# A change to a kernel

A Trainium2 kernel in raw Bass. Each change is traced through the code before it is run; then its result is given, and at the end why.

## The inputs

From the reference program:

~~~python
kernel_name = 'mk_seq_preln_d4_jaxref_r8_07a5ff'
~~~

The reference program's inputs, by name, type and shape:

~~~text
L0_attn_x: float32 [16, 256, 128]
L0_attn_Wqkv: float32 [384, 128]
L0_attn_Wproj: float32 [128, 128]
L0_attn_bproj: float32 [128]
L0_ffn_w_gate: int32 [384, 128]
L0_ffn_w_up: int32 [384, 128]
L0_ffn_w_down: int32 [128, 384]
L1_attn_Wqkv: float32 [128, 384]
L1_attn_bqkv: float32 [384]
L1_attn_Wout: float32 [128, 128]
L1_attn_bout: float32 [128]
L1_ffn_router_w: float32 [16, 128]
L1_ffn_correction_bias: float32 [16]
L1_ffn_gate_w: float32 [16, 128, 32]
L1_ffn_up_w: float32 [16, 128, 32]
L1_ffn_down_w: float32 [16, 32, 128]
L1_ffn_shared_gate_w: float32 [256, 128]
L1_ffn_shared_up_w: float32 [256, 128]
L1_ffn_shared_down_w: float32 [128, 256]
L2_attn_in_proj_w: float32 [128, 128]
L2_attn_conv_w: float32 [128, 1, 4]
L2_attn_conv_b: float32 [128]
L2_attn_W_q: float32 [128, 128]
L2_attn_W_k: float32 [128, 128]
L2_attn_W_v: float32 [128, 128]
L2_attn_W_alpha: float32 [128, 128]
L2_attn_b_alpha: float32 [128]
L2_attn_W_beta: float32 [128, 128]
L2_attn_b_beta: float32 [128]
L2_attn_out_proj_w: float32 [128, 128]
L2_ffn_W1: float32 [512, 128]
L2_ffn_b1: float32 [512]
L2_ffn_W2: float32 [128, 512]
L2_ffn_b2: float32 [128]
L3_attn_Wr: float32 [128, 2]
L3_attn_br: float32 [2]
L3_attn_step_bias: float32 [3]
L3_attn_ln1_g: float32 [128]
L3_attn_ln1_b: float32 [128]
L3_attn_ln2_g: float32 [128]
L3_attn_ln2_b: float32 [128]
L3_attn_ls1: float32 [128]
L3_attn_ls2: float32 [128]
L3_attn_Wqkv: float32 [128, 384]
L3_attn_Wout: float32 [128, 128]
L3_attn_Wgate: float32 [128, 128]
L3_attn_Win_ssm: float32 [128, 256]
L3_attn_conv_w: float32 [128, 1, 4]
L3_attn_conv_b: float32 [128]
L3_attn_Wout_ssm: float32 [128, 128]
L3_attn_Wg: float32 [128, 8]
L3_attn_W1: float32 [8, 128, 256]
L3_attn_W2: float32 [8, 256, 128]
L3_attn_W3: float32 [8, 128, 256]
L3_ffn_router_kernel_DE: float32 [128, 8]
L3_ffn_kernel_gating_EDF: float32 [8, 128, 256]
L3_ffn_kernel_up_EDF: float32 [8, 128, 256]
L3_ffn_kernel_down_EFD: float32 [8, 256, 128]
~~~

## The kernel

This version passes the check below. Parts that the changes do not touch are left out, as marked.

~~~python
from contextlib import ExitStack
import numpy as np
import concourse.bass as bass
from concourse import mybir
F32 = mybir.dt.float32
F32R = mybir.dt.float32r
BF16 = mybir.dt.bfloat16
I32 = mybir.dt.int32
ALU = mybir.AluOpType
ACT = mybir.ActivationFunctionType
AX = mybir.AxisListType
P = 128
BATCH, T, C = 16, 256, 128
TILES = BATCH * T // P
BLK = 512
NBLK = BATCH * T // BLK
H, HD = 16, 8
LN_EPS = 1e-5
BIG = 1e30
ROWS, SORTED = BATCH * T, 2 * TILES + 7
PIECES = 12
# ... lines 22 to 38 left out
class Signal:
    def __init__(self, sem, per, base):
        self.sem, self.per, self.base = sem, per, base
    def at(self, it, k=None):
# ... lines 43 to 54 left out
class Kernel:
# ... lines 56 to 60 left out
        self.ps = ctx.enter_context(nc.psum_tensor("ps", [P, 8, 512], F32))
# ... lines 62 to 66 left out
        self.scr2 = self.sb("scr2", [P, 9728])
# ... lines 68 to 71 left out
        at = 4096
# ... lines 73 to 100 left out
    def signals(self, blocks, **per):
        found = {}
        for name, n in per.items():
            if name not in self.events:
                self.events[name] = [self.sem(name), 1 if name in PRIMED else 0]
            sem, base = self.events[name]
            found[name] = Signal(sem, n, base)
# ... lines 108 to 110 left out
        at, views = 0, {}
# ... lines 112 to 116 left out
    def carve(self, *shapes, base=None):
        out, at = [], 0
        base = self.scr if base is None else base
        for s in shapes:
            n = int(np.prod(s))
            v = base[:, at:at + n]
            if len(s) == 2:
                v = v.rearrange("p (a b) -> p a b", b=s[1])
            elif len(s) == 3:
                v = v.rearrange("p (a b c) -> p a b c", b=s[1], c=s[2])
            elif len(s) == 4:
                v = v.rearrange("p (a b c d) -> p a b c d", b=s[1], c=s[2], d=s[3])
            out.append(v)
            at += n
        assert at <= base.shape[1], (at, base.shape)
        return out
# ... lines 133 to 148 left out
class Norm:
    lag = ()
    def __init__(self, k, tiles, bank, router=None, tail_t=None, scale=None, shift=None, src=None, natural=None):
        self.k, self.J, self.bank, self.router, self.tail_t = k, tiles, bank, router, tail_t
        self.scale, self.shift, self.src, self.natural = scale, shift, src, natural
# ... lines 154 to 171 left out
    def normalise(self, dve, it):
        k = self.k
        dve.wait_ge(self.e["rstd_ready"].sem, self.e["rstd_ready"].at(it))
        if begun(it):
            dve.wait_ge(self.e["turned"].sem, self.e["turned"].at(it - 1))
# ... lines 177 to 190 left out
    def pool_keep(self, pool, it):
        k = self.k
        pool.wait_ge(self.e["xt_ready"].sem, self.e["xt_ready"].at(it))
        k.step(pool)
        pool.tensor_copy(k.XT[:, bass.ts(it, self.J * P)], self.tail_t).then_inc(self.e["kept"].sem, 1)
# ... lines 196 to 199 left out
    def pe(self, pe, it):
        k = self.k
        pe.wait_ge(self.e["xn_ready"].sem, self.e["xn_ready"].at(it))
        if begun(it):
            pe.wait_ge(self.e["xt_ready"].sem, self.e["xt_ready"].at(it - 1))
        for j in range(self.J):
            ins = pe.transpose(k.ps[:, self.bank, j * P:(j + 1) * P], self.out(it, j), k.w["const"]["ident"])
        ins.then_inc(self.e["turned"].sem, 1)
    def pe_route(self, pe, it):
        k = self.k
        pe.wait_ge(self.e["xt_ready"].sem, self.e["xt_ready"].at(it))
# ... lines 211 to 217 left out
    def act(self, act, it):
        k = self.k
        act.wait_ge(self.e["turned"].sem, self.e["turned"].at(it))
        src = k.ps[:, self.bank, 0:self.J * P]
        if self.router is not None:
            if begun(it) and self.natural is None:
                act.wait_ge(self.e["kept"].sem, self.e["kept"].at(it - 1))
# ... lines 225 to 229 left out
        if self.scale is None:
            act.activation(dst, src, ACT.Copy).then_inc(self.e["xt_ready"].sem, 1)
        else:
            act.activation(dst, src, ACT.Identity, bias=self.shift, scale=self.scale).then_inc(self.e["xt_ready"].sem, 1)
# ... lines 234 to 240 left out
class TwiceNorm(Norm):
    lag = (1, 1, 2)
    def __init__(self, k, bank, scale, shift, once):
        super().__init__(k, 4, bank, scale=scale, shift=shift)
        self.once = once
        self.mv2, self.vare2, self.rstd2, self.twice, self.var2 = k.carve((2, 4, 2), (2, 4), (2, 4), (2, 4), (4,),
                                                                          base=k.scr[:, 4000:4100])
# ... lines 248 to 270 left out
    def normalise(self, dve, it):
        k, h = self.k, it % 2
        dve.wait_ge(self.e["rstd_ready"].sem, self.e["rstd_ready"].at(it))
        if it:
            dve.wait_ge(self.e["turned"].sem, self.e["turned"].at(it - 1))
# ... lines 276 to 296 left out
class AheadNorm(Norm):
# ... lines 298 to 310 left out
    def normalise(self, dve, it):
        k, h = self.k, it % 2
        dve.wait_ge(self.e["rstd_ready"].sem, self.e["rstd_ready"].at(it))
        if it:
            dve.wait_ge(self.e["turned"].sem, self.e["turned"].at(it - 1))
# ... lines 316 to 356 left out
    k.add_phase(sp=sp, pool=pool, dve=dve, act=act, pe=pe)
def phase_linear_attention(k):
    nc, ps, w, cst = k.nc, k.ps, k.w["l0"], k.w["const"]
# ... lines 360 to 363 left out
        (512,), (512,), (512,), (512,), (2, 512), (4, 128), (4, 129), (2, 144), (4, 16), (4, 128), (512,), base=k.scr2)
# ... lines 365 to 370 left out
    def there(it):
        return 0 <= it < NBLK
    def wait(eng, name, it):
        if there(it):
            eng.wait_ge(e[name].sem, e[name].at(it))
# ... lines 376 to 387 left out
    def pe(pe):
# ... lines 389 to 408 left out
        def uses(b):
# ... lines 410 to 415 left out
            ins.then_inc(e["out_ready"].sem, 1)
        def turn(c):
            wait(pe, "norm_ready", c)
            if there(c - 2):
                pe.wait_ge(ln.e["xt_ready"].sem, ln.e["xt_ready"].at(c - 2))
            for j in range(4):
                ins = pe.transpose(ps[:, 6, j * P:(j + 1) * P], o[:, j, :], cst["ident"])
            ins.then_inc(e["o_turned"].sem, 1)
        def project(c):
            wait(pe, "oT_kept", c)
            wait(pe, "proj_read", c - 1)
            for j in range(4):
                ins = pe.matmul(ps[:, 7, j * P:(j + 1) * P], oT[:, j * P:(j + 1) * P], w["wproj"], start=True, stop=True)
            ins.then_inc(e["proj_ready"].sem, 1)
# ... lines 430 to 444 left out
    def act(act):
# ... lines 446 to 452 left out
        for it in range(NBLK + 3):
            if there(it):
                feature(it, eq, rq, ps[:, 0, :], "q_ready", "q_read", "phq_ready")
            if there(it - 2):
                wait(act, "o_turned", it - 2)
                wait(act, "proj_ready", it - 3)
                act.activation(oT, ps[:, 6, :], ACT.Copy).then_inc(e["oT_kept"].sem, 1)
            if there(it):
# ... lines 461 to 463 left out
                act.activation(vb[:, :, 0:128].rearrange("p (b t) c -> p b t c", b=2), kpart(128),
                               ACT.Copy).then_inc(e["v_ready"].sem, 1)
            if there(it - 3):
                ln.act(act, it - 3)
    def dve(dve):
        dve.wait_ge(k.arrive["l0"], 16)
        def features(a):
            wait(dve, "q_read", a)
            wait(dve, "out_ready", a - 2)
# ... lines 473 to 477 left out
        def blocks(b):
            wait(dve, "prod_ready", b)
            wait(dve, "out_ready", b - 1)
# ... lines 481 to 485 left out
        def divide(c):
            wait(dve, "out_ready", c)
# ... lines 488 to 553 left out
def phase_ffn(k, w, chunks, per_y, func=ACT.Silu, b1=None, routed=0, comb=None, finish=None, ln=None,
              pre=None, store=None, consts=None, begin=None, beside=None, opening=None):
    nc, ps = k.nc, k.ps
# ... lines 557 to 561 left out
    sil, hT, acc, hu, tmp = k.carve((2, 512), (2, 512), (4, 128), (512,), (4, 128))
    gate, up, down = w
    lag = ln.lag if ln else ()
    wide = k.region[:, 0:8 * BLK].rearrange("p (b c n) -> p b c n", b=2, c=4)
    read, normed, turned, routes = (1, 4, 6, 8) if outs > 1 else (-1, 1, 2, 4)
    def pe(pe):
        if pre:
            pre(pe)
        def gu(it, c):
            if c >= 2:
                pe.wait_ge(e["h_ready"].sem, e["h_ready"].at(it, c - 1))
            else:
                if begun(it):
                    pe.wait_ge(e["h_ready"].sem, e["h_ready"].at(it - 1, chunks - 1 + c))
# ... lines 576 to 586 left out
            ins.then_inc(e["gu_ready"].sem, 1)
            if c < routed:
                pe.wait_ge(e["widened"].sem, e["widened"].at(it, c + 1))
                for j in range(4):
                    ins = pe.matmul(ps[:, 6, j * P:(j + 1) * P], wide[:, it % 2, c, j * P:(j + 1) * P],
                                    k.w["const"]["ident"], start=True, stop=True)
                ins.then_inc(e["spread"].sem, 1)
        def dn(it, c):
            y = c // per_y
            pe.wait_ge(e["h_ready"].sem, e["h_ready"].at(it, c + 1))
# ... lines 597 to 602 left out
            for j in range(4):
                ins = pe.matmul(ps[:, 4 + y % 2, j * P:(j + 1) * P], hT[:, c % 2, j * P:(j + 1) * P],
                                down[:, c * P:(c + 1) * P], start=(c % per_y == 0 and j == 0),
                                stop=(c % per_y == per_y - 1), skip_group_check=True)
            ins.then_inc(e["down_done"].sem, 1)
        def body(it, late):
# ... lines 609 to 611 left out
            for c in range(2, chunks):
                gu(it, c)
                dn(it, c - 1)
                if c == turned:
# ... lines 616 to 636 left out
    def act(act):
        def one(it, c):
            act.wait_ge(e["gu_ready"].sem, e["gu_ready"].at(it, c + 1))
            if gated:
                if c >= 2:
                    act.wait_ge(e["h_ready"].sem, e["h_ready"].at(it, c - 1))
                else:
                    if begun(it):
                        act.wait_ge(e["h_ready"].sem, e["h_ready"].at(it - 1, chunks - 1 + c))
                act.activation(sil[:, c % 2, :], ps[:, 2 * (c % 2), :], func).then_inc(e["act_ready"].sem, 1)
            else:
# ... lines 648 to 652 left out
                act.activation(hT[:, c % 2, :], ps[:, 2 * (c % 2), :], func, bias=b1[:, c:c + 1]).then_inc(e["h_ready"].sem, 1)
        def body(it, late):
            one(it, 0)
            one(it, 1)
            for c in range(2, chunks):
                one(it, c)
                if c == turned:
# ... lines 660 to 675 left out
    def dve(dve):
# ... lines 677 to 687 left out
        def body(it, late):
            if read < 0:
                late(0)
            for c in range(chunks):
                if gated:
                    dve.wait_ge(e["act_ready"].sem, e["act_ready"].at(it, c + 1))
# ... lines 694 to 699 left out
                    if c < routed:
                        dve.tensor_tensor(hu, ps[:, s, :], sil[:, c % 2, :], ALU.mult)
                        dve.drain()
                        dve.wait_ge(e["spread"].sem, e["spread"].at(it, c + 1))
                        dve.tensor_tensor(hT[:, c % 2, :], ps[:, 6, :], hu, ALU.mult).then_inc(e["h_ready"].sem, 1)
                        dve.drain().then_inc(e["spread_read"].sem, 1)
                    else:
                        dve.tensor_tensor(hT[:, c % 2, :], ps[:, s, :], sil[:, c % 2, :],
                                          ALU.mult).then_inc(e["h_ready"].sem, 1)
# ... lines 709 to 782 left out
def phase_route_groups(k):
    w = k.w["l1f"]
    scores_ready = k.sem("scores_ready")
    score, sb, marked, hi, lo, best, least, beside, gs, d1, d2, d3, won, top8, total = k.carve(
# ... lines 787 to 790 left out
    def dve(dve):
        dve.wait_ge(k.arrive["l1f"], 16)
        dve.wait_ge(scores_ready, 1)
        dve.tensor_tensor(sb, score, row4(w["bias"], TILES), ALU.add)
# ... lines 795 to 854 left out
def attention_buffers(k):
    Vp, ob = k.carve((2, 8, 96), (512,), base=k.scr2[:, 6144:8704])
    wqk, wo, rd = k.carve((2, 128), (128,), (4, 8), base=k.scr2[:, 8960:9728])
    nf, bqk, bvc = k.carve((2, 4, 8), (2,), (1,), base=k.small[:, 384:480])
    return (Vp, ob, wqk, wo, rd, nf, bqk, bvc) + tuple(k.carve(
        (2, 4, 256), (2, 4, 256), (2, 4, 256), (2, 256), (2, 2, 4, 32), (2, 2, 128), base=k.scr_r))
class Opening:
    def __init__(self, pe, act, dve, sp):
        self.pe, self.act, self.dve, self.sp = pe, act, dve, sp
class AttentionConstants:
# ... lines 865 to 910 left out
    def dve(self, dve):
        k, w = self.k, self.w
        bvc, sel = attention_buffers(k)[7], attention_buffers(k)[13]
        code, prod = k.carve((8,), (128,), base=k.scr2[:, 9400:9728])
        rows_of = lambda at: k.w["const"]["ident"][:, at:at + 100:33]
# ... lines 916 to 919 left out
        dve.tensor_reduce(code[:, 4:5], k.w["const"]["ident"][:, 16:128:32], AX.X, ALU.add)
# ... lines 921 to 927 left out
        if self.biased:
            dve.wait_ge(k.arrive[self.name], 16)
            dve.tensor_tensor(prod, k.w["const"]["ident"], w["bv"], ALU.mult)
# ... lines 931 to 938 left out
def phase_attention(k, name, w, biased, causal, finish, ln, front, sort=None, spares=None):
    nc, ps, cst = k.nc, k.ps, k.w["const"]
# ... lines 941 to 944 left out
    PT, on, oT, tmp = k.carve((2, 4, 512), (2, 128), (256,), (2, 128), base=k.scr)
# ... lines 946 to 954 left out
    def here(c, half):
# ... lines 956 to 960 left out
    def heads_out(sp, c):
        for half in range(2):
# ... lines 963 to 966 left out
            sig = here(c, half)
# ... lines 968 to 973 left out
    def project(pe, c):
        x = k.XT[:, c * 256:c * 256 + 256]
        for n in range(2):
            ins = pe.matmul(both_heads(c, n), wqk[:, n, :], x, start=True, stop=True)
        ins.then_inc(e["qk_ready"].sem, 1)
    def high(act, c):
        act.wait_ge(e["qk_ready"].sem, e["qk_ready"].at(c))
        if has(c - 2):
            act.wait_ge(here(c, 0).sem, here(c, 0).at(c // 2 - 1))
            act.wait_ge(here(c, 1).sem, here(c, 1).at(c // 2 - 1))
        for n in range(2):
            act.activation(split[:, c % 2, 2 * n, :], both_heads(c, n), ACT.Identity,
                           bias=bqk[:, n:n + 1]).then_inc(e["qk_high"].sem, 1)
    def low(dve, c):
        if has(c - 2):
            dve.wait_ge(here(c, 0).sem, here(c, 0).at(c // 2 - 1))
            dve.wait_ge(here(c, 1).sem, here(c, 1).at(c // 2 - 1))
# ... lines 991 to 1034 left out
    def pe(pe):
        pe.wait_ge(k.arrive["mask"], 16)
        pe.wait_ge(k.arrive["l1f"], 16)
        def turned_scores(b, s, turn):
            g, x, half, par = s // 2, s % 2, s // 4, b % 2
            pair = (2 * x, 2 * x + 1)
            if turn == 0:
# ... lines 1042 to 1047 left out
            if turn in (1, 2):
                kt = turn - 1
# ... lines 1050 to 1053 left out
            if turn == 3:
# ... lines 1055 to 1061 left out
            if turn == 4 and causal:
# ... lines 1063 to 1067 left out
        def scores(c, p, turn):
            g, x, par = p // 2, p % 2, c % 2
            if turn == 0:
                if p % 4 == 0:
                    sig = here(c, p // 4)
# ... lines 1073 to 1077 left out
            if turn in (1, 2):
                qt = turn - 1
# ... lines 1080 to 1083 left out
                if turn == 2 and not causal:
                    ins.then_inc(e["nat_ready"].sem, 1)
            if turn == 4 and causal:
# ... lines 1087 to 1105 left out
        def turn_values(c):
# ... lines 1107 to 1111 left out
            for n in range(4):
                ins = pe.transpose(ps[:, 7, n * P:(n + 1) * P], ob[:, n * P:(n + 1) * P], cst["ident"])
            ins.then_inc(e["o_turned"].sem, 1)
        def turn_heads(c):
            pe.wait_ge(e["heads_ready"].sem, e["heads_ready"].at(c))
            for t in range(2):
                ins = pe.transpose(ps[:, 7, t * P:(t + 1) * P], on[:, t, :], cst["ident"])
            ins.then_inc(e["heads_turned"].sem, 1)
        def project_next(c):
# ... lines 1121 to 1126 left out
            if has(c - 4):
                pe.wait_ge(ln.e["xt_ready"].sem, ln.e["xt_ready"].at(c - 4))
            project(pe, c)
        def turn_maxima(c, half):
            pe.wait_ge(e["comb_ready"].sem, e["comb_ready"].at(c, half + 1))
            if half:
                if has(c + 2):
                    pe.wait_ge(e["qk_split"].sem, e["qk_split"].at(c + 2))
                if has(c - 2):
                    pe.wait_ge(ln.e["xt_ready"].sem, ln.e["xt_ready"].at(c - 2))
# ... lines 1137 to 1146 left out
            for qt in range(2):
                ins = pe.transpose(ps[:, 7, qt * P:qt * P + P],
                                   comb[:, half, qt].rearrange("p a c -> p (a c)").bitcast(F32), cst["ident"])
# ... lines 1150 to 1160 left out
        def route(c):
            pe.wait_ge(ln.e["xt_ready"].sem, ln.e["xt_ready"].at(c))
# ... lines 1163 to 1169 left out
        for b, s in steps:
            c, p = nat_of(b, s)
            for turn in range(5):
                if has(b):
                    turned_scores(b, s, turn)
                if has(c):
                    scores(c, p, turn)
# ... lines 1177 to 1211 left out
    def act(act):
# ... lines 1213 to 1221 left out
        def keep_maxima(c, half):
# ... lines 1223 to 1229 left out
            act.activation(mt[:, half, :], ps[:, 7, 0:256], ACT.Copy).then_inc(e["mt_kept"].sem, 1)
        def keep_values(c):
# ... lines 1232 to 1234 left out
            for m in range(2):
                ins = act.activation(vh[:, c % 2, :, m, :].rearrange("p a (n c) -> p a n c", c=16)[:, :, 0:3:2, 0:HD],
                                     ps[:, 7, 256:512].rearrange("p (a n m d) -> p m a n d", n=2, m=2, d=HD)[:, m], ACT.Copy)
            ins.then_inc(e["v_kept"].sem, 1)
        def keep_sums(c):
# ... lines 1240 to 1242 left out
            act.activation(ob, ps[:, 6, :], ACT.Copy).then_inc(e["o_kept"].sem, 1)
        def keep_heads(c):
# ... lines 1245 to 1247 left out
            if biased:
                ins = act.activation(oT, ps[:, 7, 0:256], ACT.Identity, bias=bvc)
            else:
                ins = act.activation(oT, ps[:, 7, 0:256], ACT.Copy)
            ins.then_inc(e["heads_kept"].sem, 1)
        def keep_logits(c):
            act.wait_ge(ln.e["logits_ready"].sem, ln.e["logits_ready"].at(c))
            n = ln.router.shape[1]
            act.activation(k.logits[:, 2 * c:2 * c + 2, 0:n], ps[:, 7, 256:256 + 2 * n].rearrange("p (j n) -> p j n", n=n),
                           ACT.Copy).then_inc(ln.e["logits_read"].sem, 1)
# ... lines 1258 to 1277 left out
    def dve(dve):
# ... lines 1279 to 1291 left out
        def normalised(c):
# ... lines 1293 to 1295 left out
            turned = ps[:, 7, :].rearrange("p (n a u d) -> p n a u d", a=8, u=2, d=HD)
            dve.reciprocal(rd, turned[:, :, :, 1, 0])
            dve.drain()
            for m in range(2):
                ins = dve.tensor_tensor(on.rearrange("p t (a m d) -> p m t a d", m=2, d=HD)[:, m],
                                        turned[:, 2 * m:2 * m + 2, :, 0, :],
# ... lines 1302 to 1329 left out
    front(Opening(project, high, low, heads_out))
# ... lines 1331 to 1339 left out
def phase_delta_inputs(k, qkv, alpha, beta, la, gam):
    nc, ps, cst, w = k.nc, k.ps, k.w["const"], k.w["l2a"]
# ... lines 1342 to 1344 left out
    c, sg, xc, gt, sq, n2, rn, mean, bias = k.carve(
# ... lines 1346 to 1351 left out
    def there(it):
        return 0 <= it < NBLK
    def wait(eng, name, it, n=None):
        if there(it):
            eng.wait_ge(e[name].sem, e[name].at(it, n))
    def heads(ap):
        return ap.rearrange("p t (b d) -> p t b d", d=64)
    def pe(pe):
        pe.wait_ge(k.arrive["l2a"], 16)
        for n, rows in enumerate((w["ba"], w["bb"])):
            ins = pe.transpose(ps[:, 7, n * P:(n + 1) * P], rows, cst["ident"])
        ins.then_inc(bias_turned, 1)
        pe.wait_ge(means_set, 1)
        def project(it):
            wait(pe, "conv_ready", it - 1)
            pe.matmul(ps[:, 0, :], w["win"], k.XT[:, cols(it)], start=True, stop=True).then_inc(e["xp_ready"].sem, 1)
# ... lines 1368 to 1390 left out
        for it in range(-1, NBLK + 1):
            if there(it + 1):
                project(it + 1)
# ... lines 1394 to 1403 left out
        pe.matmul(ps[:, 0, 0:64], cst["upinc"], flat, start=True, stop=True)
        pe.matmul(ps[:, 0, 64:128], cst["gt"], flat, start=True, stop=True).then_inc(last["log_sums"].sem, 1)
    def act(act):
# ... lines 1407 to 1410 left out
        def gate(it, n):
            wait(act, "gate_turned", it, n + 1)
            wait(act, "means_ready", it - 1)
            act.activation(gt[:, n, :], ps[:, 4 + n, :], ACT.Sigmoid,
                           bias=bias[:, n:n + 1]).then_inc(e["gate_kept"].sem, 1)
        act.wait_ge(means_set, 1)
        for it in range(-1, NBLK):
            if there(it):
# ... lines 1419 to 1422 left out
                act.activation(qkv[:, tl(it), 0:256], ps[:, 1:3, :].rearrange("p a (j c) -> p (a j) c", c=256),
                               ACT.Copy).then_inc(e["qk_kept"].sem, 1)
            if there(it + 1):
                conv_gate(it + 1)
            if there(it):
                gate(it, 1)
                wait(act, "v_ready", it)
                act.activation(qkv[:, tl(it), 256:384], tiles4(ps[:, 3, :]), ACT.Copy).then_inc(e["v_read"].sem, 1)
# ... lines 1431 to 1439 left out
    def dve(dve):
        halves = cst["bd64"].rearrange("p (h d) -> p h d", d=64)[:, :, 0]
# ... lines 1442 to 1444 left out
        dve.tensor_copy(bias, ps[:, 7, 0:2 * P].rearrange("p (n c) -> p n c", c=P)[:, :, 0])
# ... lines 1446 to 1463 left out
        def scale(it):
# ... lines 1465 to 1469 left out
        for it in range(-1, NBLK):
# ... lines 1471 to 1476 left out
            if there(it - 1):
                scale(it - 1)
        scale(NBLK - 1)
# ... lines 1480 to 1484 left out
def phase_delta_rule(k, qkv, beta, la, gam):
    nc, ps, cst, w = k.nc, k.ps, k.w["const"], k.w["l2a"]
    LV = 6
    e = k.signals(NBLK, sums_ready=1, dim_ready=1, ratio_sum=2, ratio_exp=2, ratio_ready=2, qk_turned=4,
# ... lines 1489 to 1491 left out
                  u1_ready=1, u1_kept=1, o_ready=1, oT_kept=1, out_ready=1, out_read=1)
    ln = Norm(k, 4, 7)
    slu, ratio, fade, kqo = k.carve((8, 128), (8, 128), (8, 128), (2, 2, 384))
    tri, Y0, XY, T1, XTm, levels, first, eye, U, S, R, oT, wkt, dim = k.carve(
        (2, 8, 256), (8, 64), (2, 2, 4, 64), (8, 64), (8, 128), (5, 64), (64,), (64,), (4, 128), (2, 128), (2, 128),
        (512,), (2, 128), (2, 128), base=k.scr2)
# ... lines 1498 to 1516 left out
    def turned(a, t):
        return kqe[:, t // 2, :] if t % 2 == 0 else kqo[:, a % 2, t // 2, :]
    def there(it):
        return 0 <= it < NBLK
    def wait(eng, name, it, n=None):
        if there(it):
            eng.wait_ge(e[name].sem, e[name].at(it, n))
    def pool(pool):
# ... lines 1525 to 1527 left out
        def window(it):
# ... lines 1529 to 1538 left out
            if there(a):
                wait(pool, "ratio_sum", a - 1)
                logs = la[:, tl(a), :].rearrange("p t h -> p (t h)")
                pool.tensor_tensor(slu, row4(cst["upinc"], 8), spread_last(logs, P), ALU.mult).then_inc(e["sums_ready"].sem, 1)
                pool.drain()
                rates = beta[:, tl(a), :].rearrange("p t h -> p (t h)")
                pool.tensor_tensor(fade, row4(cst["upinc"], 8), spread_last(rates, P), ALU.mult)
# ... lines 1546 to 1555 left out
    def pe(pe):
        pe.transpose(ps[:, 7, 0:P], cst["lvl"][:, 0:P], cst["ident"]).then_inc(masks[1], 1)
        pe.wait_ge(masks[0], 1)
        def ratio_sums(a, c):
            wait(pe, "sums_ready", a)
            wait(pe, "tri_kept", a - 1)
            pe.matmul(ps[:, 4 + c, :], cst["gt"], slu[:, units(c)].rearrange("p u c -> p (u c)"), start=True,
                      stop=True).then_inc(e["ratio_sum"].sem, 1)
        def turn_qk(a, t):
# ... lines 1565 to 1572 left out
            for n, src in enumerate(srcs):
                ins = pe.transpose(ps[:, 4 + t % 2, n * P:(n + 1) * P], src, cst["ident"])
            ins.then_inc(e["qk_turned"].sem, 1)
        def squares(a, c):
            wait(pe, "qk_kept", a)
            wait(pe, "tri_kept", a, 2 * c)
            for t in range(2 * c, 2 * c + 2):
                for h in range(2):
                    ins = pe.matmul(ps[:, 4 + h, 256 * (t % 2):256 * (t % 2) + 256], turned(a, t)[hs(h), 0:128],
                                    turned(a, t)[hs(h), 0:256], start=True, stop=True)
# ... lines 1583 to 1654 left out
        def first_values(v):
            wait(pe, "corner_kept", v)
            wait(pe, "out_read", v - 1)
# ... lines 1658 to 1662 left out
        def state(v):
            wait(pe, "u0_kept", v)
            wait(pe, "wkt_ready", v)
            if there(v - 2):
                pe.wait_ge(ln.e["xt_ready"].sem, ln.e["xt_ready"].at(v - 2))
# ... lines 1668 to 1670 left out
        def carry(v):
            wait(pe, "s_kept", v)
            for b in range(2):
                pe.matmul(ps[:, 7, (2 + b) * P:(3 + b) * P], turned(v, 2 * b + 1)[:, 0:128], S[:, b, :], start=True,
                          stop=True)
            for b in range(2):
                ins = pe.matmul(ps[:, 6, (2 * b + 1) * P:(2 * b + 2) * P], S[:, b, :], turned(v, 2 * b + 1)[:, 256:384],
# ... lines 1678 to 1693 left out
        def project(v):
            wait(pe, "oT_kept", v)
            for t in range(4):
                ins = pe.matmul(ps[:, 6, t * P:(t + 1) * P], oT[:, t * P:(t + 1) * P], w["wout"], start=True, stop=True)
            ins.then_inc(e["out_ready"].sem, 1)
        def gap(it, n):
            a, v, z = it + 1, it - 1, it - 2
            if there(v):
# ... lines 1702 to 1711 left out
                if n == 9:
                    project(v)
# ... lines 1714 to 1745 left out
    def act(act):
        def four(bank, n, rows):
            return ps[rows, bank, 256 * n:256 * n + 256].rearrange("p (n c) -> p n c", c=64)
        def keep_xy(it, l, hf):
            wait(act, "xy_ready", it, 2 * l + hf + 1)
            if l < LV - 1:
                ins = act.activation(XY[:, hf].rearrange("p s n c -> p (s n c)"), ps[:, 2 * hf + 1, :], ACT.Copy)
            else:
# ... lines 1754 to 1757 left out
                act.activation(XY[parts[0], hf, 0], four(2 * hf + 1, 0, parts[0]), ACT.Copy)
                for a in range(2):
                    ins = act.activation(XTm[parts[a], units(hf), 64 * a:64 * a + 64], four(2 * hf + 1, 1, parts[a]), ACT.Copy)
            ins.then_inc(e["xy_kept"].sem, 1)
        def keep_corner(it, hf):
            wait(act, "corner_ready", it, hf + 1)
            act.activation(XTm[parts[0], units(hf), 64:128], four(2 * hf, 0, parts[0]),
                           ACT.Copy).then_inc(e["corner_kept"].sem, 1)
# ... lines 1766 to 1770 left out
        def keep_qk(a, t):
# ... lines 1772 to 1777 left out
            act.activation(turned(a, t), ps[:, 4 + t % 2, 0:n], ACT.Copy).then_inc(e["qk_kept"].sem, 1)
        def keep_values(v, c):
# ... lines 1780 to 1783 left out
            act.activation(chunk(U, c), tiles4(ps[:, 6 + c, 0:256]), ACT.Copy).then_inc(e[name + "kept"].sem, 1)
        def keep_outputs(v):
            wait(act, "o_ready", v)
            wait(act, "out_ready", v - 1)
            act.activation(oT, ps[:, 6, :], ACT.Copy).then_inc(e["oT_kept"].sem, 1)
# ... lines 1789 to 1823 left out
    def dve(dve):
        lvl = cst["lvl"].rearrange("p (l c) -> p l c", c=P)
        for a in range(2):
            c = slice(64 * a, 64 * a + 64)
            dve.tensor_copy(levels[parts[a]], lvl[parts[a], 1:6, c])
            dve.tensor_copy(eye[parts[a], :], cst["ident"][parts[a], c])
# ... lines 1830 to 1875 left out
        def keep_state(v):
            wait(dve, "s_ready", v)
            wait(dve, "carry_ready", v - 1)
            dve.tensor_tensor(S, tiles4(ps[:, 7, 0:256]), row4(cst["bd64"], 2), ALU.mult).then_inc(e["s_kept"].sem, 1)
# ... lines 1880 to 1885 left out
        def subtract_rows(v):
            wait(dve, "out_ready", v)
            xb = k.X[:, tl(v), :]
            dve.tensor_tensor(xb, xb, tiles4(ps[:, 6, :]), ALU.subtract)
            dve.drain().then_inc(e["out_read"].sem, 1)
# ... lines 1891 to 1923 left out
def phase_mix_inputs(k, xp, ssm, gate, wsum, opening):
    nc, ps, w, cst = k.nc, k.ps, k.w["l3a"], k.w["const"]
    e = k.signals(NBLK, xz_ready=1, nat_in=1, z_gate=1, g_gate=1, r_biased=1, r_kept=1, conv_ready=1, conv_gate=1, ssm_in=1,
                  ssm_out=1, ssm_read=1)
    c, sg, zg, u, share, wr, br, hl = k.carve((2, 512), (512,), (2, 512), (2, 512), (32, 5), (5,), (5,), (3, 32))
# ... lines 1929 to 1934 left out
    def there(it):
        return 0 <= it < NBLK
    def wait(eng, name, it):
        if there(it):
            eng.wait_ge(e[name].sem, e[name].at(it))
    def pe(pe):
        pe.wait_ge(router_set, 1)
        def project(it):
            wait(pe, "conv_ready", it - 1)
            pe.matmul(ps[:, 0, :], w["win"][:, 0:P], k.XT[:, cols(it)], start=True, stop=True)
            wait(pe, "z_gate", it - 1)
            pe.matmul(ps[:, 1, :], w["win"][:, P:2 * P], k.XT[:, cols(it)], start=True,
                      stop=True).then_inc(e["xz_ready"].sem, 1)
# ... lines 1948 to 1961 left out
        for it in range(-2, NBLK):
            if there(it + 2):
                project(it + 2)
# ... lines 1965 to 1972 left out
    def act(act):
# ... lines 1974 to 1985 left out
        def share_of(it):
            wait(act, "g_gate", it)
            wait(act, "r_kept", it)
            for t in range(4 * it, 4 * it + 4):
                act.activation(gate[:, t, :], gate[:, t, :], ACT.Copy, scale=share[:, t, 0:1])
        def keep(it):
            wait(act, "ssm_out", it)
            for j in range(4):
                t = 4 * it + j
                ins = act.activation(ssm[:, t, :], ps[:, 4, j * P:(j + 1) * P], ACT.Identity, scale=share[:, t, 4:5])
# ... lines 1996 to 2065 left out
class Dispatch:
    def __init__(self, k, rows, weights, soft, factor=None):
# ... lines 2068 to 2071 left out
        self.kept = k.XT[:, 0:TILES * (P + 1)].rearrange("p (t c) -> p t c", c=P + 1)
        self.names = self.kept.bitcast(I32)[:, :, P:P + 1].rearrange("p t a -> p (t a)")
# ... lines 2074 to 2077 left out
        name, self.number, self.tile_no, self.first_row, self.base, at8, self.sel, self.both, self.prod, self.found, self.t = (
            k.carve((2, 32), (2, 32), (32,), (8,), (8,), (4, 8), (4, 2, 8), (5, 8), (4, 2, 8), (4, 2), (4,), base=self.room))
        self.no, self.at8 = name.bitcast(I32), at8.bitcast(mybir.dt.uint32)
        self.down, self.gap, self.r = k.carve((TILES, 8), (TILES,), (TILES,), base=self.room)
# ... lines 2082 to 2084 left out
    def prepare(self, dve):
# ... lines 2086 to 2096 left out
        dve.tensor_copy(self.base, self.first_row)
# ... lines 2098 to 2118 left out
    def exps(self, act):
        o = self.once
        act.wait_ge(o["shifted"].sem, o["shifted"].at(0))
        act.activation(self.down, self.down, ACT.Exp).then_inc(o["prob_exp"].sem, 1)
# ... lines 2123 to 2127 left out
    def shift(self, dve):
        dve.tensor_tensor(self.down, self.top8, self.top8[:, :, 0:1].broadcast_to([P, TILES, 8]),
                          ALU.subtract).then_inc(self.once["shifted"].sem, 1)
    def weigh(self, dve):
        o, gap, r, second = self.once, self.gap, self.r, self.down[:, :, 1]
        dve.wait_ge(o["prob_exp"].sem, o["prob_exp"].at(0))
        dve.tensor_reduce(r, self.down, AX.X, ALU.add)
# ... lines 2135 to 2141 left out
    def share(self, dve):
        o, w, gap, r, second = self.once, self.weights, self.gap, self.r, self.down[:, :, 1]
# ... lines 2144 to 2159 left out
    def rank(self, pe, b, out):
# ... lines 2161 to 2169 left out
        pe.matmul(out.rearrange("p (t n) -> p t n", n=8), k.w["const"]["ident"], row4(self.base, 5), start=False, stop=True,
                  skip_group_check=True).then_inc(e["ranked"].sem, 1)
    def places(self, dve, b, out):
# ... lines 2173 to 2177 left out
        dve.tensor_copy(self.base, up[:, 4])
# ... lines 2179 to 2197 left out
    def send(self, pool, b, n, tiles=range(4)):
        for t in tiles:
            t += 4 * b
            pool.indirect_dma_start(self.rows, bass.IndirectOffsetOnAxis(ap=self.place[:, n, t:t + 1], axis=0),
                                    self.kept[:, t, :], None).then_inc(self.sent[2 * n + b % 2].sem, 16)
# ... lines 2203 to 2205 left out
    def tables(self, dve, room):
        n_rows, over, tiles, low, upto, tile, done, of, before, whole = self.k.carve(
            (8,), (8, 32), (8,), (8, 8), (8,), (72,), (72, 8), (72,), (72,), (2, 72), base=room)
        dve.tensor_tensor(n_rows, self.base, self.first_row, ALU.subtract)
        dve.tensor_tensor(low, spread_last(self.tile_no[:, 0:8], 8), row4(self.tile_no[:, 0:8], 8), ALU.is_ge)
        for n in range(3):
            dve.tensor_scalar(tile[:, 32 * n:min(32 * n + 32, 72)], self.tile_no[:, 0:min(32, 72 - 32 * n)], 32.0 * n, None,
                              ALU.add)
        dve.drain()
        dve.tensor_scalar(self.tile_no, self.tile_no, float(P), None, ALU.mult)
        dve.drain()
        dve.tensor_tensor(over, spread_last(n_rows, 32), row4(self.tile_no, 8), ALU.is_gt)
        dve.drain()
        dve.tensor_reduce(tiles, over, AX.X, ALU.add)
        dve.drain()
        dve.tensor_tensor(low, low, row4(tiles, 8), ALU.mult)
        dve.drain()
        dve.tensor_reduce(upto, low, AX.X, ALU.add)
        dve.drain()
        dve.tensor_tensor(done, row4(upto, 72), spread_last(tile, 8), ALU.is_le)
        dve.drain()
        dve.tensor_reduce(of, done, AX.X, ALU.add)
        dve.drain()
        dve.tensor_tensor(done, done, row4(tiles, 72), ALU.mult)
        dve.drain()
        dve.tensor_reduce(before, done, AX.X, ALU.add)
        dve.drain()
        dve.tensor_tensor(before, tile, before, ALU.subtract)
        dve.tensor_scalar(whole[:, 0, :], of, 7.0, 256.0, ALU.min, ALU.mult)
        dve.tensor_scalar(of, of, float(ROWS), None, ALU.mult)
        dve.drain()
        dve.scalar_tensor_tensor(whole[:, 1, :], before, float(P), of, ALU.mult, ALU.add)
        dve.drain()
        dve.tensor_copy(self.table, whole)
        dve.drain()
def phase_sorted_experts(k, d, w, results, arrive, affine=None, scale=None, beside=None, load=None, pieces=1):
# ... lines 2242 to 2251 stand in the diff
    def wait(eng, name, j):
        if there(j):
            eng.wait_ge(e[name].sem, e[name].at(j))
    def landed(eng, j):
        if there(j):
            eng.wait_ge(stores[j % 4].sem, stores[j % 4].at(j // 4))
# ... lines 2258 to 2267 stand in the diff
            arrived(sp, j - 4)
            sp.dma_start(xin[:, j % IN, :], d.rows[bass.ds(row, P), :]).then_inc(loads[j % 4].sem, 16)
    def pe(pe):
# ... lines 2271 to 2348 stand in the diff
    def pool(pool):
        for j in range(SORTED):
            wait(pool, "out_read", j)
            landed(pool, j - 4)
            pool.indirect_dma_start(results, bass.IndirectOffsetOnAxis(ap=names[:, j % IN, P:P + 1], axis=0),
                                    y[:, j % OUT, :], None).then_inc(stores[j % 4].sem, 16)
        for j in range(SORTED - OUT, SORTED):
            landed(pool, j)
    k.add_phase(sp=sp, pe=pe, act=act, dve=dve, pool=pool)
class Gathered:
    def __init__(self, k, results, weights, into, places=2):
        self.k, self.weights, self.into, self.places = k, weights, into, places
        self.there = results[0:2 * TILES * P, :].rearrange("(n p t) c -> n p t c", n=2, p=P)
        self.e = k.signals(NBLK, rows_done=1)
        self.back = [k.signals(NBLK // places, **{"load_%d" % n: 32})["load_%d" % n] for n in range(places)]
        self.y, = k.carve((places, 8, P))
    def sp(self, sp, b):
        if b >= self.places:
            sp.wait_ge(self.e["rows_done"].sem, self.e["rows_done"].at(b - self.places))
        for n in range(2):
            sp.dma_start(self.y[:, b % self.places, 4 * n:4 * n + 4, :], self.there[n, :, 4 * b:4 * b + 4, :]).then_inc(
                self.back[b % self.places].sem, 16)
    def dve(self, dve, b):
        dve.wait_ge(self.back[b % self.places].sem, self.back[b % self.places].at(b // self.places))
        for n in range(2):
            for j in range(4):
                t = 4 * b + j
                ins = dve.scalar_tensor_tensor(self.into[:, t, :], self.y[:, b % self.places, 4 * n + j, :],
                                               self.weights[:, n, t:t + 1], self.into[:, t, :], ALU.mult, ALU.add)
            if n == 0:
                dve.drain()
        ins.then_inc(self.e["rows_done"].sem, 1)
        dve.drain()
def phase_between(k, g, d, ln):
# ... lines 2383 to 2403 left out
    def pe(pe):
        pe.wait_ge(k.arrive["l3f"], 16 * PIECES)
# ... lines 2406 to 2428 left out
    k.add_phase(sp=sp, dve=dve, pe=pe, act=act, pool=pool)
def phase_last_rows(k, g, out):
# ... lines 2431 to 2443 left out
    def act(act):
        for b in range(NBLK):
            arrived(act, b)
            for j in range(4):
                y = g.y[:, b % g.places, 4 + j, :]
                ins = act.activation(y, y, ACT.Copy, scale=g.weights[:, 1, 4 * b + j:4 * b + j + 1])
# ... lines 2450 to 2464 left out
    k.add_phase(sp=sp, act=act, dve=dve, pool=pool)
def eight_layers(nc, dram):
    with ExitStack() as ctx:
# ... lines 2468 to 2472 left out
        def add_y(bias=None):
            def finish(dve, it, acc, tmp, e):
                y = tiles4(k.ps[:, 4, :])
                xb = X[:, bass.ts(it, 4), :]
                if bias is None:
                    dve.tensor_tensor(xb, xb, y, ALU.add)
                else:
                    dve.tensor_tensor(tmp, y, row4(bias), ALU.add)
# ... lines 2481 to 2485 left out
        def add_attention(dve, it, y, tmp, e):
            dve.tensor_tensor(tmp, y, row4(k.w["l1a"]["bout"], 2), ALU.add).then_inc(e["proj_read"].sem, 1)
            dve.drain()
            xb = X[:, bass.ts(it, 2), :]
            dve.tensor_tensor(xb, xb, tmp, ALU.add)
            dve.drain()
        tail_t = k.scr2[:, 8704:8960]
# ... lines 2493 to 2526 left out
        phase_ffn(k, (w["gate"], w["up"], w["down"]), 6, 6, routed=4, finish=add_y(), ln=Norm(k, 4, 7),
# ... lines 2528 to 2546 left out
        def blend(dve, it, y, tmp, e):
            tl = bass.ts(it, 2)
# ... lines 2549 to 2558 left out
        phase_attention(k, "l3a", w, False, False, blend,
                        Norm(k, 2, 7, router=w["wg"], tail_t=tail_t, scale=w["g2"], shift=w["be2"],
                             src=lambda t: xp[:, t, :], natural=d.kept),
                        lambda opening: phase_mix_inputs(k, xp, ssm, gate, k.small[:, 320:352], opening), sort=d,
                        spares=spares)
        def late_load(sp, n):
            width = k.wload["l3f"].shape[1]
            part = slice(n * width // PIECES, (n + 1) * width // PIECES)
# ... lines 2567 to 2569 left out
        phase_sorted_experts(k, d, (both_of("l3m"), m["down"]), results, k.arrive["l3m"], affine=(w["g2"], w["be2"]),
                             scale=ls2, beside=halted, load=late_load)
        g = Gathered(k, results, d.weights, X)
        d = Dispatch(k, rows_f, two_weights(k.combine.rearrange("p t c -> p (t c)")[:, P:P + 64]), True)
        phase_between(k, g, d, Norm(k, 4, 7, router=f["router"], tail_t=k.scr2[:, 8192:8704], natural=d.kept))
        phase_sorted_experts(k, d, (both_of("l3f"), f["down"]), results, k.arrive["l3f"], pieces=PIECES)
# ... lines 2576 to 2605 left out
def constants():
    f = np.float32
    i, j = np.arange(P)[:, None], np.arange(P)[None, :]
    c = {"ident": i == j, "low": i >= j, "upinc": i <= j, "gt": i > j}
# ... lines 2610 to 2623 left out
def layout(x):
# ... lines 2625 to 2634 left out
    w["l1f"] = dict(router=g("L1_ffn_router_w").T, bias=rows(g("L1_ffn_correction_bias")),
                    gate=np.concatenate([flat(g("L1_ffn_gate_w")), g("L1_ffn_shared_gate_w").T], 1),
                    up=np.concatenate([flat(g("L1_ffn_up_w")), g("L1_ffn_shared_up_w").T], 1),
                    down=np.concatenate([chunked(g("L1_ffn_down_w").reshape(512, P)),
# ... lines 2639 to 2655 left out
    w["l3m"] = dict(gate=flat(g(n + "W1")), up=flat(g(n + "W3")), down=chunked(g(n + "W2").reshape(2048, P)))
    w["l3f"] = dict(router=g("L3_ffn_router_kernel_DE"), gate=flat(g("L3_ffn_kernel_gating_EDF")),
                    up=flat(g("L3_ffn_kernel_up_EDF")), down=chunked(g("L3_ffn_kernel_down_EFD").reshape(2048, P)))
# ... lines 2659 to 2678 left out
~~~

## The check

Each version is built for the chip and then run in the instruction-level simulator with its race detector on. The run must end, and the outputs must be finite and agree with the reference within bounds. A version can fail by a data race, a semaphore race, a deadlock, NaN or inf, wrong values, a read of memory that it has not written, or a refusal by the build. The simulator fills memory that was never written with NaN and refuses most reads of bytes that still belong to an earlier tile.

## Change 1, to the kernel above

~~~diff
--- before.py
+++ after.py
@@ -2242,10 +2242,11 @@
     ps, cst = k.ps, k.w["const"]
     gate_up_of, down = w
     e = k.signals(SORTED, turned=1, xt_ready=1, kept=1, gu_ready=1, act_ready=1, h_ready=1, out_ready=1, out_read=1)
-    IN, OUT = 8, 4
+    IN, OUT, DEEP = 16, 4, 4
     loads = [k.signals((SORTED - n + 3) // 4, **{"load_%d" % n: 16})["load_%d" % n] for n in range(4)]
     stores = [k.signals((SORTED - n + 3) // 4, **{"scatter_%d" % n: 16})["scatter_%d" % n] for n in range(4)]
-    xin, xT, sil, hT, y, here = k.carve((IN, P + 1), (2, P), (2, 2 * P), (2, 2 * P), (OUT, P), (2, 2, 2 * P))
+    xin, xT, sil, hT = k.carve((IN, P + 1), (DEEP, P), (DEEP, 2 * P), (DEEP, 2 * P))
+    here, y = k.carve((DEEP, 2, 2 * P), (OUT, P), base=k.scr2[:, 6144:8704])
     names = xin.bitcast(I32)
     def there(j):
         return 0 <= j < SORTED
@@ -2258,10 +2259,16 @@
     def arrived(eng, j):
         if there(j):
             eng.wait_ge(loads[j % 4].sem, loads[j % 4].at(j // 4))
+    def turned_at(j):
+        return ps[:, j % 2, 256 * (j // 2 % 2):256 * (j // 2 % 2) + P]
+    def hidden_at(j):
+        return ps[:, 2 + j % DEEP, :]
+    def out_at(j):
+        return ps[:, 6 + j % 2, 256 * (j // 2 % 2):256 * (j // 2 % 2) + P]
     def sp(sp):
         for j in range(SORTED):
-            if load and j >= 2 * IN and j % 4 == 0 and j < 2 * IN + 4 * PIECES:
-                load(sp, (j - 2 * IN) // 4)
+            if load and j >= 16 and j % 4 == 0 and j < 16 + 4 * PIECES:
+                load(sp, (j - 16) // 4)
             row = sp.value_load(d.table[0:1, 1, j:j + 1], min_val=0, max_val=8 * ROWS + 6 * P)
             wait(sp, "turned", j - IN)
             landed(sp, j - IN)
@@ -2271,78 +2278,78 @@
         pe.wait_ge(arrive, 16 * pieces)
         def turn(j):
             arrived(pe, j)
-            wait(pe, "xt_ready", j - 2)
-            pe.transpose(ps[:, j % 2, 0:P], xin[:, j % IN, 0:P], cst["ident"]).then_inc(e["turned"].sem, 1)
+            wait(pe, "xt_ready", j - DEEP)
+            pe.transpose(turned_at(j), xin[:, j % IN, 0:P], cst["ident"]).then_inc(e["turned"].sem, 1)
         def gate_up(j):
             wait(pe, "xt_ready", j)
             wait(pe, "kept", j)
-            wait(pe, "h_ready", j - 2)
+            wait(pe, "h_ready", j - DEEP)
             for n in range(2):
                 for c in range(2):
-                    ins = pe.matmul(ps[:, 2 + j % 2, 256 * n + P * c:256 * n + P * c + P],
-                                    here[:, j % 2, n, P * c:P * c + P], xT[:, j % 2, :], start=True, stop=True)
+                    ins = pe.matmul(hidden_at(j)[:, 256 * n + P * c:256 * n + P * c + P],
+                                    here[:, j % DEEP, n, P * c:P * c + P], xT[:, j % DEEP, :], start=True, stop=True)
             ins.then_inc(e["gu_ready"].sem, 1)
         def project(j):
             at = pe.value_load(d.table[0:1, 0, j:j + 1], min_val=0, max_val=7 * 256)
             wait(pe, "h_ready", j)
-            wait(pe, "out_read", j - 2)
+            wait(pe, "out_read", j - 4)
             for c in range(2):
-                ins = pe.matmul(ps[:, 4 + j % 2, 0:P], hT[:, j % 2, P * c:P * c + P], down[:, bass.ds(at + P * c, P)],
+                ins = pe.matmul(out_at(j), hT[:, j % DEEP, P * c:P * c + P], down[:, bass.ds(at + P * c, P)],
                                 start=(c == 0), stop=(c == 1))
             ins.then_inc(e["out_ready"].sem, 1)
-        for j in range(-2, SORTED + 1):
+        for j in range(-4, SORTED + 2):
             if there(j):
                 gate_up(j)
-            if there(j + 2):
-                turn(j + 2)
-            if there(j - 1):
-                project(j - 1)
+            if there(j + 4):
+                turn(j + 4)
+            if there(j - 2):
+                project(j - 2)
     def act(act):
         act.wait_ge(arrive, 16 * pieces)
         def keep_weights(j):
             at = act.value_load(d.table[0:1, 0, j:j + 1], min_val=0, max_val=7 * 256)
-            wait(act, "gu_ready", j - 2)
-            act.activation(here[:, j % 2], gate_up_of[:, :, bass.ds(at, 256)], ACT.Copy).then_inc(e["kept"].sem, 1)
+            wait(act, "gu_ready", j - DEEP)
+            act.activation(here[:, j % DEEP], gate_up_of[:, :, bass.ds(at, 256)], ACT.Copy).then_inc(e["kept"].sem, 1)
         def keep_turned(j):
             wait(act, "turned", j)
-            wait(act, "gu_ready", j - 2)
+            wait(act, "gu_ready", j - DEEP)
             if affine:
-                ins = act.activation(xT[:, j % 2, :], ps[:, j % 2, 0:P], ACT.Identity, scale=affine[0], bias=affine[1])
+                ins = act.activation(xT[:, j % DEEP, :], turned_at(j), ACT.Identity, scale=affine[0], bias=affine[1])
             else:
-                ins = act.activation(xT[:, j % 2, :], ps[:, j % 2, 0:P], ACT.Copy)
+                ins = act.activation(xT[:, j % DEEP, :], turned_at(j), ACT.Copy)
             ins.then_inc(e["xt_ready"].sem, 1)
-        for j in range(-2, SORTED):
+        for j in range(-3, SORTED):
             if j == 2:
                 d.exps(act)
             if j == 5:
                 d.gap_exps(act)
             if there(j):
                 wait(act, "gu_ready", j)
-                wait(act, "h_ready", j - 2)
-                act.activation(sil[:, j % 2, :], ps[:, 2 + j % 2, 0:256], ACT.Silu).then_inc(e["act_ready"].sem, 1)
-            if there(j + 2):
-                keep_turned(j + 2)
-                keep_weights(j + 2)
+                wait(act, "out_ready", j - DEEP)
+                act.activation(sil[:, j % DEEP, :], hidden_at(j)[:, 0:256], ACT.Silu).then_inc(e["act_ready"].sem, 1)
+            if there(j + 3):
+                keep_turned(j + 3)
+                keep_weights(j + 3)
     def dve(dve):
         d.shift(dve)
-        for j in range(SORTED + 1):
+        for j in range(SORTED + 3):
             if j == 4:
                 d.weigh(dve)
             if j == 8:
                 d.share(dve)
             if there(j):
                 wait(dve, "act_ready", j)
-                wait(dve, "out_ready", j - 2)
-                dve.tensor_tensor(hT[:, j % 2, :], ps[:, 2 + j % 2, 256:512], sil[:, j % 2, :],
+                wait(dve, "out_ready", j - DEEP)
+                dve.tensor_tensor(hT[:, j % DEEP, :], hidden_at(j)[:, 256:512], sil[:, j % DEEP, :],
                                   ALU.mult).then_inc(e["h_ready"].sem, 1)
-            if there(j - 1):
-                wait(dve, "out_ready", j - 1)
-                landed(dve, j - 1 - OUT)
-                out = ps[:, 4 + (j - 1) % 2, 0:P]
+            if there(j - 3):
+                wait(dve, "out_ready", j - 3)
+                landed(dve, j - 3 - OUT)
+                out = out_at(j - 3)
                 if scale is None:
-                    ins = dve.tensor_copy(y[:, (j - 1) % OUT, :], out)
+                    ins = dve.tensor_copy(y[:, (j - 3) % OUT, :], out)
                 else:
-                    ins = dve.tensor_tensor(y[:, (j - 1) % OUT, :], out, scale, ALU.mult)
+                    ins = dve.tensor_tensor(y[:, (j - 3) % OUT, :], out, scale, ALU.mult)
                 ins.then_inc(e["out_read"].sem, 1)
             if beside and j < TILES:
                 beside(dve, j)
~~~

### Trace

1. Hunks in order.
 - Sizes: IN 8→16, new DEEP=4. `here` and `y` move to `k.scr2[:, 6144:8704]`; xT, sil, hT and here get 4 slots.
 - Helpers: `turned_at` (banks 0-1, two column halves), `hidden_at` (banks 2-5), `out_at` (banks 6-7, two halves). The load condition becomes literal 16.
 - PE: waits go from j-2 to j-4, turn runs 4 ahead, project 2 behind.
 - ACT: keeps 3 ahead, the sil wait moves from h_ready to out_ready.
 - DVE: the output read lags by 3.

2. Space. scr: 16·129=2064, plus 512+1024+1024, gives 4624 words. `phase_attention` already carves 4096+256+256+256=4864 from `k.scr`, so it fits. scr2 slice: 4·2·256=2048 plus 4·128=512 gives 2560 = 8704-6144, exact. y falls at columns 8192:8704, the place of `tail_t` in `phase_between`. The exit loop `landed(pool, j)` drains the scatters of y before this phase's end. How phases are separated is in lines left out. During attention `Vp` and `ob` use the same slice beside the `d` buffers, so d's room is not visibly there.

3. Load hunk. 2·IN was 16, so `j >= 16` and the `(j - 16) // 4` index are unchanged.

4. xin reuse. For j=16, slot 0: sp waits turned(0) and landed(0), so both the transpose and the scatter that uses `names[:, 0, P:P+1]` are over. Semaphore loads[0] is kept to one transfer by `arrived(sp, j - 4)`; 16 is a multiple of 4, so `landed(sp, j-16)` uses the matching store semaphore. This closes.

5. SBUF slots at j=4, all slot 0. xT and here are overwritten after gu_ready(0), the last reader. hT is overwritten after out_ready(0). sil is overwritten by ACT after out_ready(0); project(0) waited for h_ready(0), which DVE raises when its read of sil is complete. y slot 0 at j=4 waits landed(0). All close. First reads are preceded by xt_ready, kept, act_ready and h_ready.

6. Hang? PE trip i: gate_up(i), turn(i+4), project(i-2). ACT trip i: silu(i), keeps of i+3. DVE trip i: product i, output i-3. First: turn(0..3) at trips -4..-1; ACT trip -3 keeps tile 0; gate_up(0) follows. Middle, i=20: gate_up(20) needs the keeps from ACT trip 17, which need gu_ready(17), out_ready(13) and turned(20), from PE trips 17, 15 and 16. project(18) needs h_ready(18) and out_read(14), made on DVE trip 17 from out_ready(14), PE trip 16. Every need points backwards. Last, SORTED=71: PE ends at trip 72 with project(70); DVE ends at trip 73 with output 70; ACT trip 67 keeps tile 70. No cycle, no missing trip.

7. Hidden banks. gate_up(4) writes bank 2 after h_ready(0); DVE's product follows act_ready(0), so both readers of bank 2 are done. Each bank belongs to one tile at a time. This closes for banks 2-5.

8. Turned banks. turned_at(0)=bank 0 columns 0:128; turned_at(2)=bank 0 columns 256:384; turned_at(4)=bank 0 columns 0:128. The bytes are guarded by `wait(pe, "xt_ready", j - DEEP)`. Is the bank guarded? The Trainium skill's PSUM page states that two engines in one bank and 32-partition quadrant at once collide, even at disjoint columns, and asks for guards by bank, not address. turn(2) waits for arrived(2) and xt_ready(-2), the latter empty. ACT's keep_turned(0) reads bank 0 after turned(0). On PE, turn(2) at trip -2 follows turn(1) with only its load in between; nothing waits for xt_ready(0). ACT's read of columns 0:128 and PE's write of 256:384 are unordered.

9. Does a later wait close the steady state? turn(j+2) sits in PE trip j-2, after gate_up(j-2), which waits xt_ready and kept of j-2 only. keep_turned(j) is in ACT trip j-3, after silu(j-3) and the keeps of j-1. For j=20: turn(22) is ordered after ACT's keeps of 18, while ACT reads tile 20 two keeps later. No wait joins them. The old code waited xt_ready(j-2), the same-bank predecessor; that wait went with this hunk.

10. Output banks. project(j) waits `out_read` of j-4. out_at(20) and out_at(18) are bank 6, halves 0 and 1. DVE reads out_at(18) on trip 21, after product 21. PE's project(20) needs h_ready(20) and out_read(16), and gate_up(22) ahead of it needs nothing later from DVE than h_ready(18). So the write of bank 6 and DVE's read of bank 6 are unordered as well. start=True clears bits over the whole bank, but tile 18's sum is already finished, so values alone would survive.

11. Operands: transposes and matmuls write fp32 PSUM, 128 columns within one bank; ACT and DVE read PSUM. Pool touches only SBUF. Nothing illegal appears.

12. Weighing: bytes, counts and progress hold. Banks 0-1 between PE and ACT, and 6-7 between PE and DVE, are shared by two live tiles without order, the first from turn(2) against keep_turned(0). The forecast is a PSUM bank conflict under the race check, with the residual doubt that overlap in a given schedule, or a byte-only check, could let it through.

Verdict before the run: it fails with a data race (chance of passing: 33 in 100).

### Result

The version failed with a data race.

~~~text
PsumBankConflict: PSUM bank conflict (core 0): PE WRITE(ps) and the earlier Activation READ(ps) both use PSUM bank 0, partitions 0-31, and nothing orders them: the earlier instruction is Activation instruction #1116 and engine PE is only synchronized with Activation instructions through #1115.
Prior Instruction I-23331 : ACT Activation wait:S[turned]>=81 out=[dt.float32@scr_set+2064:[[4992, 128], [1, 128]]] in=[dt.float32@ps_set:[[4096, 128], [1, 128]], dt.float32@w_l3a_set+10:[[2200, 128], [1, 1]], dt.float32@w_l3a_set+9:[[2200, 128], [1, 1]], 0] func=ActivationFunctionType.Identity  update:S[xt_ready]++1
Current Instruction I-15451 :  PE Matmult wait:S[load_2]>=2064 out=[dt.float32@ps_set+256:[[4096, 128], [1, 128]]] in=[dt.float32@w_const_set:[[2198, 128], [1, 128]], dt.float32@scr_set+258:[[4992, 128], [1, 128]]] start_tensor_calc=True stop_tensor_calc=True is_transpose=True tile_size=(128, 128) tile_position=(0, 0)  update:S[turned]++1
~~~

## Trying a fix

Steps 8 and 9 found this fault: the Activation READ into `scr_set+2064` is `keep_turned(0)`; PE's `Matmult` to `ps_set+256` from `scr_set+258` is `turn(2)`, both in bank 0. Same-bank waits must return at distance 2, also for step 10's banks 6 and 7.

~~~diff
--- before.py
+++ after.py
@@ -2279,5 +2279,5 @@
         def turn(j):
             arrived(pe, j)
-            wait(pe, "xt_ready", j - DEEP)
+            wait(pe, "xt_ready", j - 2)
             pe.transpose(turned_at(j), xin[:, j % IN, 0:P], cst["ident"]).then_inc(e["turned"].sem, 1)
         def gate_up(j):
@@ -2293,5 +2293,5 @@
             at = pe.value_load(d.table[0:1, 0, j:j + 1], min_val=0, max_val=7 * 256)
             wait(pe, "h_ready", j)
-            wait(pe, "out_read", j - 4)
+            wait(pe, "out_read", j - 2)
             for c in range(2):
                 ins = pe.matmul(out_at(j), hT[:, j % DEEP, P * c:P * c + P], down[:, bass.ds(at + P * c, P)],
~~~

Each write of banks 0, 1, 6 and 7 now follows the read of that bank's previous tile. The new risk is a deadlock: PE trip i needs `xt_ready` of i+2 from ACT trip i-1, and `out_read` of i-4 from DVE trip i-1. Both rest on `gate_up(i-1)` and earlier work, so no cycle closes. The main doubt left is an unseen owner of the slice of `k.scr2`. Chance of passing: 85 in 100.

The patched version passed the check.

The pass bears out that distance-2 waits order both bank pairs without a deadlock, and that the slice of `k.scr2` clashes with nothing the check sees. It was not run on a chip. The patch cures the fault; tile j's write can no longer overlap the read of tile j-2, so the column halves buy no depth. That the pair is tiles 0 and 2 is likely, since the base of `turned` comes from left-out phases. Neither hunk was run alone.

## Why change 1 failed

The rule that decides the case is printed in the message (same bank, partitions 0-31, unordered) and stated by the Trainium skill's PSUM page: guard by bank and quadrant, not by address. Before the change, `wait(pe, "xt_ready", j - 2)` and `wait(pe, "out_read", j - 2)` named the previous tile of the same bank.

A run on a chip could go wrong too: the page measured TensorE writes against ScalarE reads in one bank and quadrant as `PSUM_COLLISION` with mostly wrong reads, whenever the two overlap in time.

The trace in hindsight. The forecast was right, by the real cause. Step 8 decided it, and the printed offsets 0 and 256 fit it. Step 9's "only" passes over the wait of gate_up(j-2) for h_ready(j-6), which carries ACT's work only up to silu(j-6), ahead of the keeps of j-2 on ACT, and so changes nothing, and step 11's "Pool touches only SBUF" passes over its scatter's write to `results`. The result settles the doubt of step 12 whether a check by bytes alone would let the pair through: disjoint columns are refused.

Step 10's second fault is real in the code: project(20) waits out_read(16) while DVE reads tile 18 in bank 6. No message reports it. The patched version lacks it, by `wait(pe, "out_read", j - 2)`.

Step 2 leaves phase separation to left-out lines, and its remark on the place of d's room is a guess.

To carry over. When a change packs a second live tile into another column range of a PSUM bank and lengthens the reuse wait to match, check that every other engine's access to that bank and quadrant is still ordered, not only the accesses to the same bytes.
